# Recurrent gate products moved to scaled fp16 halves: start-up scale computation, operand splits, and rescheduled seeding and projection

A Trainium2 kernel in raw Bass, reviewed for correctness before it was run.

## The reference

~~~python
import numpy as np
import jax
import jax.numpy as jnp
def _softmax(x, axis=-1):
    return jax.nn.softmax(x, axis=axis)
def _gelu(x):
    return jax.nn.gelu(x, approximate=True)
def _silu(x):
    return jax.nn.silu(x)
def _sigmoid(x):
    return jax.nn.sigmoid(x)
def _layernorm(x, axis=-1, eps=1e-05):
    m = jnp.mean(x, axis=axis, keepdims=True)
    v = jnp.var(x, axis=axis, keepdims=True)
    return (x - m) / jnp.sqrt(v + eps)
def _scatter_add(tgt, idx, src, axis=0):
    return tgt.at[idx].add(src)
def _segment_sum(src, seg, n):
    return jax.ops.segment_sum(src, seg, n)
kernel_name = 'mk_cond_resid_d1_seqx_r4_1c1c8f'
def setup_inputs(seed: int=0):
    np.random.seed(seed)
    _w = jnp.asarray
    def _rec_inputs():
        import jax
        import jax.numpy as jnp
        _rk = jax.random.key(seed)
        x = 4.136e-05 + 0.9999 * jax.random.normal(jax.random.fold_in(_rk, 1), (128, 64, 256), jnp.float32)
        _lenS = 64 - jax.random.randint(jax.random.fold_in(_rk, 7), (128,), 0, max(1, 64 // 4) + 1, jnp.int32)
        _lenS2 = 64 - jax.random.randint(jax.random.fold_in(_rk, 8), (128,), 0, max(1, 64 // 4) + 1, jnp.int32)
        cond_1024 = -0.00608245 + 1.00131 * jax.random.normal(jax.random.fold_in(_rk, 11), (128, 256), jnp.float32)
        return (x, cond_1024)
    x, cond_1024 = _rec_inputs()
    def _L0_cond_setup():
        import jax, jax.numpy as jnp
        import numpy as np
        B, T, D_IN, V_IN, E = (64, 128, 256, 256, 256)
        key = jax.random.key(seed)
        ks = jax.random.split(key, 16)
        s = 0.01
        return {'video': jax.random.normal(ks[0], (B, V_IN), jnp.float32), 'seq': jax.random.normal(ks[1], (B, T, D_IN), jnp.float32), 'W_z': jax.random.normal(ks[2], (D_IN, E), jnp.float32) * s, 'U_z': jax.random.normal(ks[3], (E, E), jnp.float32) * s, 'C_z': jax.random.normal(ks[4], (V_IN, E), jnp.float32) * s, 'b_z': jnp.zeros((E,), jnp.float32), 'W_r': jax.random.normal(ks[5], (D_IN, E), jnp.float32) * s, 'U_r': jax.random.normal(ks[6], (E, E), jnp.float32) * s, 'C_r': jax.random.normal(ks[7], (V_IN, E), jnp.float32) * s, 'b_r': jnp.zeros((E,), jnp.float32), 'W': jax.random.normal(ks[8], (D_IN, E), jnp.float32) * s, 'U': jax.random.normal(ks[9], (E, E), jnp.float32) * s, 'C': jax.random.normal(ks[10], (V_IN, E), jnp.float32) * s, 'b': jnp.zeros((E,), jnp.float32)}
    _L0_cond_all = _L0_cond_setup()
    _L0_cond_in = {k: v for k, v in _L0_cond_all.items() if k in ('W_z', 'U_z', 'C_z', 'b_z', 'W_r', 'U_r', 'C_r', 'b_r', 'W', 'U', 'C', 'b')}
    del _L0_cond_all
    return {'x': x, 'cond_1024': cond_1024, 'L0_cond_W_z': _L0_cond_in['W_z'], 'L0_cond_U_z': _L0_cond_in['U_z'], 'L0_cond_C_z': _L0_cond_in['C_z'], 'L0_cond_b_z': _L0_cond_in['b_z'], 'L0_cond_W_r': _L0_cond_in['W_r'], 'L0_cond_U_r': _L0_cond_in['U_r'], 'L0_cond_C_r': _L0_cond_in['C_r'], 'L0_cond_b_r': _L0_cond_in['b_r'], 'L0_cond_W': _L0_cond_in['W'], 'L0_cond_U': _L0_cond_in['U'], 'L0_cond_C': _L0_cond_in['C'], 'L0_cond_b': _L0_cond_in['b']}
def reference(x, cond_1024, L0_cond_W_z, L0_cond_U_z, L0_cond_C_z, L0_cond_b_z, L0_cond_W_r, L0_cond_U_r, L0_cond_C_r, L0_cond_b_r, L0_cond_W, L0_cond_U, L0_cond_C, L0_cond_b):
    import jax
    import jax.numpy as jnp
    def _L0_cond_ref(video, seq, W_z, U_z, C_z, b_z, W_r, U_r, C_r, b_r, W, U, C, b):
        import jax, jax.numpy as jnp
        import numpy as np
        B, T, D_IN, V_IN, E = (64, 128, 256, 256, 256)
        vz = video @ C_z + b_z
        vr = video @ C_r + b_r
        vh = video @ C + b
        xz = jnp.einsum('btd,de->bte', seq, W_z)
        xr = jnp.einsum('btd,de->bte', seq, W_r)
        xh = jnp.einsum('btd,de->bte', seq, W)
        def step(h, xs):
            xzt, xrt, xht = xs
            z = jax.nn.sigmoid(xzt + h @ U_z + vz)
            r = jax.nn.sigmoid(xrt + h @ U_r + vr)
            hh = jnp.tanh(xht + r * h @ U + vh)
            h_new = (1.0 - z) * h + z * hh
            return (h_new, h_new)
        h0 = jnp.zeros((seq.shape[0], U.shape[0]), seq.dtype)
        xs = (jnp.swapaxes(xz, 0, 1), jnp.swapaxes(xr, 0, 1), jnp.swapaxes(xh, 0, 1))
        _, out_t = jax.lax.scan(step, h0, xs)
        return jnp.swapaxes(out_t, 0, 1)
    x = x + _L0_cond_ref(cond_1024, x, L0_cond_W_z, L0_cond_U_z, L0_cond_C_z, L0_cond_b_z, L0_cond_W_r, L0_cond_U_r, L0_cond_C_r, L0_cond_b_r, L0_cond_W, L0_cond_U, L0_cond_C, L0_cond_b)
    return x
_drawn_inputs = setup_inputs
def setup_inputs(seed=0):
    import zlib
    import numpy as np
    out = dict(_drawn_inputs(seed))
    spreads = {'L0_cond_b_z': (0.0, 0.8), 'L0_cond_b_r': (0.0, 2.0), 'L0_cond_b': (0.0, 0.1)}
    factors = {'L0_cond_W_z': 7.153,
     'L0_cond_U_z': 45.033,
     'L0_cond_C_z': 8.0,
     'L0_cond_W_r': 25.469,
     'L0_cond_U_r': 64.0,
     'L0_cond_C_r': 8.0,
     'L0_cond_U': 4.04}
    for name, (base, spread) in spreads.items():
        noise = np.random.default_rng([zlib.crc32(name.encode()), seed]).standard_normal(out[name].shape)
        drawn = base * np.exp(spread * noise) if base else spread * noise
        out[name] = jnp.asarray(drawn.astype(out[name].dtype))
    for name, factor in factors.items():
        out[name] = (out[name] * factor).astype(out[name].dtype)
    return out
~~~

## The kernel before

This version passed the check below.

~~~python
from contextlib import ExitStack
import concourse.bass as bass
from concourse import mybir
ALU = mybir.AluOpType
ACT = mybir.ActivationFunctionType
F32 = mybir.dt.float32
F32R = mybir.dt.float32r
P = 128
NC = 2
PAIR = 2
RING = 4
R, H, Z = 0, 1, 2
TILES = [(R, 0), (H, 0), (R, 1), (H, 1), (Z, 0), (Z, 1)]
def gated_recurrence(nc, x, cond, Wz, Uz, Cz, bz, Wr, Ur, Cr, br, W, U, C, b, out):
    B, T, D = x.shape
    E = U.shape[1]
    PAIRS = T // PAIR
    TURNS = PAIRS // RING
    assert B == P and D == NC * P and E == NC * P and TURNS * RING * PAIR == T
    Ws, Us, Cs, bs = (Wr, W, Wz), (Ur, U, Uz), (Cr, C, Cz), (br, b, bz)
    with ExitStack() as ctx:
        def sb(name, shape, dt=F32):
            return ctx.enter_context(nc.sbuf_tensor(name, shape, dt))
        def pb(name, shape):
            return ctx.enter_context(nc.psum_tensor(name, shape, F32))
        def sem(name):
            return ctx.enter_context(nc.semaphore(name))
        w_raw = sb("w_raw", [P, 3, NC, E])
        w_hi = sb("w_hi", [P, 3, NC, E], F32R)
        w_lo = sb("w_lo", [P, 3, NC, E], F32R)
        u = sb("u", [P, 3, NC, E])
        c_w = sb("c_w", [P, 3, NC, E])
        bias = sb("bias", [P, 3, NC])
        cond_sb = sb("cond_sb", [B, NC * P])
        cond_t = sb("cond_t", [P, NC, B])
        ident = sb("ident", [P, P])
        v = sb("v", [P, len(TILES), PAIR, B])
        x_ring = sb("x_ring", [B, RING, PAIR, D])
        y_ring = sb("y_ring", [B, RING, PAIR, E])
        xt_hi = sb("xt_hi", [P, 2, NC, PAIR * B], F32R)
        xt_lo = sb("xt_lo", [P, 2, NC, PAIR * B], F32R)
        h = sb("h", [P, 2, NC, B])
        r = sb("r", [P, NC, B])
        z = sb("z", [P, NC, B])
        rh = sb("rh", [P, NC, B])
        hh = sb("hh", [P, NC, B])
        zhh = sb("zhh", [P, NC, B])
        zh = sb("zh", [P, NC, B])
        pre = [[pb(f"pre{s}{k}", [P, 2, PAIR, B]) for k in range(3)] for s in range(2)]
        x_ps = pb("x_ps", [P, NC, PAIR * B])
        y_ps = pb("y_ps", [P, 2, E])
        def tile_of(s, i):
            return pre[s][i // 2][:, i % 2]
        def pre_of(s, gate, m):
            return tile_of(s, TILES.index((gate, m)))
        u_loaded = sem("u_loaded")
        w_loaded = sem("w_loaded")
        cond_loaded = sem("cond_loaded")
        x_loaded = [sem(f"x_loaded{k}") for k in range(RING)]
        y_stored = [sem(f"y_stored{k}") for k in range(RING)]
        zeroed = sem("zeroed")
        ident_ready = sem("ident_ready")
        h0_ready = sem("h0_ready")
        w_hi_ready = sem("w_hi_ready")
        w_lo_ready = sem("w_lo_ready")
        banks_marked = sem("banks_marked")
        cond_turned = sem("cond_turned")
        cond_t_ready = sem("cond_t_ready")
        v_summed = sem("v_summed")
        v_ready = sem("v_ready")
        seeded = sem("seeded")
        x_turned = sem("x_turned")
        xt_hi_ready = sem("xt_hi_ready")
        xt_lo_ready = sem("xt_lo_ready")
        r_summed = sem("r_summed")
        z_summed = sem("z_summed")
        hh_summed = sem("hh_summed")
        r_ready = sem("r_ready")
        z_ready = sem("z_ready")
        hh_ready = sem("hh_ready")
        rh_ready = sem("rh_ready")
        zh_ready = sem("zh_ready")
        zhh_ready = sem("zhh_ready")
        h_ready = sem("h_ready")
        h_turned = sem("h_turned")
        y_ready = sem("y_ready")
        def turns(eng, body):
            with eng.Fori(0, TURNS - 1) as i:
                body(i * RING, i, False)
            body((TURNS - 1) * RING, TURNS - 1, True)
        block = ctx.enter_context(nc.Block())
        @block.sync
        def _(sp):
            def load_pair(pair, slot):
                sp.dma_start(x_ring[:, slot], x[:, bass.ds(pair * PAIR, PAIR), :]).then_inc(x_loaded[slot], 16)
            sp.dma_start(cond_sb[:], cond).then_inc(cond_loaded, 16)
            sp.dma_start(x_ring[:, 0], x[:, 0:PAIR, :]).then_inc(x_loaded[0], 16)
            for g in range(3):
                sp.dma_start(w_raw[:, g], Ws[g].rearrange("(k p) e -> p k e", p=P)).then_inc(w_loaded, 16)
            for k in range(1, RING):
                load_pair(k, k)
            for g in range(3):
                sp.dma_start(u[:, g], Us[g].rearrange("(k p) e -> p k e", p=P)).then_inc(u_loaded, 16)
            def body(pair0, turn, last):
                for k in range(RING):
                    sp.wait_ge(y_ready, PAIR * (pair0 + k + 1) + 1)
                    sp.dma_start(out[:, bass.ds((pair0 + k) * PAIR, PAIR), :], y_ring[:, k]).then_inc(y_stored[k], 16)
                    if not last:
                        load_pair(pair0 + k + RING, k)
            turns(sp, body)
            for k in range(RING):
                sp.wait_ge(y_stored[k], 16 * TURNS)
        @block.gpsimd
        def _(pool):
            nc.gpsimd.memset(ident[:], 0.0).then_inc(zeroed, 1)
            pool.wait_ge(zeroed, 1)
            nc.gpsimd.affine_select(out=ident[:], in_=ident[:], compare_op=ALU.not_equal, fill=1.0, base=0,
                                    pattern=[[-1, P]], channel_multiplier=1).then_inc(ident_ready, 1)
        @block.tensor
        def _(pe):
            def turn_x(pair, s, slot, turn):
                pe.wait_ge(x_loaded[slot], 16 * (turn + 1))
                if not (isinstance(pair, int) and pair == 0):
                    pe.wait_ge(xt_lo_ready, NC * pair)
                for c in range(NC):
                    for j in range(PAIR):
                        mm = nc.tensor.transpose(x_ps[:, c, j * B:(j + 1) * B],
                                                 x_ring[:, slot, j, c * P:(c + 1) * P], ident[:])
                mm.then_inc(x_turned, 1)
            def project(pair, s, tiles):
                for i in tiles:
                    g, m = TILES[i]
                    cols = slice(m * P, (m + 1) * P)
                    pe.wait_ge(seeded, len(TILES) * pair + 2 * (i // 2) + 2)
                    if i == 0:
                        pe.wait_ge(xt_hi_ready, pair + 1)
                    dst = tile_of(s, i)
                    for k in range(NC):
                        nc.tensor.matmul(dst, w_hi[:, g, k, cols], xt_hi[:, s, k], start=False, stop=False,
                                         skip_group_check=True)
                        nc.tensor.matmul(dst, w_lo[:, g, k, cols], xt_hi[:, s, k], start=False, stop=False,
                                         skip_group_check=True)
                    if i == 0:
                        pe.wait_ge(xt_lo_ready, NC * (pair + 1))
                    for k in range(NC):
                        nc.tensor.matmul(dst, w_hi[:, g, k, cols], xt_lo[:, s, k], start=False, stop=False,
                                         skip_group_check=True)
            def times_u(g, s, j, moving, k, m):
                return nc.tensor.matmul(pre_of(s, g, m)[:, j], u[:, g, k, m * P:(m + 1) * P], moving,
                                        start=False, stop=(k == NC - 1), skip_group_check=True)
            def turn_h(t, par):
                pe.wait_ge(y_ready, t)
                pe.wait_ge(h_ready, NC * (t + 1))
                for c in range(NC):
                    mm = nc.tensor.transpose(y_ps[:, par, c * P:(c + 1) * P], h[:, par, c], ident[:])
                mm.then_inc(h_turned, 1)
            pe.wait_ge(w_hi_ready, 1)
            for s in range(2):
                for k in range(3):
                    mm = nc.tensor.matmul(pre[s][k][:], w_hi[:, 0, 0, 0:P], w_hi[:, 0], start=True, stop=True)
            mm.then_inc(banks_marked, 1)
            pe.wait_ge(ident_ready, 1)
            pe.wait_ge(cond_loaded, 16 * 7)
            for c in range(NC):
                mm = nc.tensor.transpose(x_ps[:, c, 0:B], cond_sb[:, c * P:(c + 1) * P], ident[:])
            mm.then_inc(cond_turned, 1)
            pe.wait_ge(cond_t_ready, 1)
            for i, (g, m) in enumerate(TILES):
                if i >= 2:
                    pe.wait_ge(v_ready, i - 1)
                for k in range(NC):
                    mm = nc.tensor.matmul(y_ps[:, 0, 0:B], c_w[:, g, k, m * P:(m + 1) * P], cond_t[:, k],
                                          start=(k == 0), stop=(k == NC - 1)) if i % 2 == 0 else \
                        nc.tensor.matmul(x_ps[:, 0, 0:B], c_w[:, g, k, m * P:(m + 1) * P], cond_t[:, k],
                                         start=(k == 0), stop=(k == NC - 1))
                mm.then_inc(v_summed, 1)
            pe.wait_ge(v_ready, len(TILES))
            turn_x(0, 0, 0, 0)
            turn_x(1, 1, 1, 0)
            pe.wait_ge(w_lo_ready, 1)
            project(0, 0, range(len(TILES)))
            pe.wait_ge(u_loaded, 48)
            def body(pair0, turn, last):
                for q in range(RING):
                    pair, s = pair0 + q, q % 2
                    for j in range(PAIR):
                        t, old = PAIR * pair + j, (j + 1) % 2
                        for k in range(NC):
                            pe.wait_ge(h_ready, NC * t + k + 1)
                            for m in range(NC):
                                mm = times_u(R, s, j, h[:, old, k], k, m)
                                if k == NC - 1:
                                    mm.then_inc(r_summed, 1)
                        for m in range(NC):
                            for k in range(NC):
                                mm = times_u(Z, s, j, h[:, old, k], k, m)
                        mm.then_inc(z_summed, 1)
                        for k in range(NC):
                            pe.wait_ge(rh_ready, NC * t + k + 1)
                            for m in range(NC):
                                if k == 0 and m == 1:
                                    pe.wait_ge(r_ready, NC * t + 2)
                                mm = times_u(H, s, j, rh[:, k], k, m)
                                if k == NC - 1:
                                    mm.then_inc(hh_summed, 1)
                        turn_h(t, old)
                        if j == 0 and not (last and q >= RING - 2):
                            turn_x(pair + 2, s, (q + 2) % RING, turn + (q + 2) // RING)
                        if not (last and q == RING - 1):
                            half = len(TILES) // PAIR
                            project(pair + 1, 1 - s, range(j * half, (j + 1) * half))
            turns(pe, body)
            turn_h(T, (T - 1) % 2)
        @block.scalar
        def _(act):
            def seed(pair, s, tiles):
                for i in tiles:
                    nc.scalar.copy(tile_of(s, i), v[:, i]).then_inc(seeded, 1)
            def take_xt_hi(pair, s):
                act.wait_ge(x_turned, pair + 1)
                if not (isinstance(pair, int) and pair < 2):
                    act.wait_ge(r_summed, NC * PAIR * (pair - 2) + 1)
                nc.scalar.copy(xt_hi[:, s], x_ps[:]).then_inc(xt_hi_ready, 1)
            for g in range(3):
                act.dma_start(c_w[:, g], Cs[g].rearrange("(k p) e -> p k e", p=P)).then_inc(cond_loaded, 16)
            for g in range(3):
                act.dma_start(bias[:, g], bs[g].rearrange("(k p) -> p k", p=P),
                              allow_slow_non_contiguous=True).then_inc(cond_loaded, 16)
            act.wait_ge(cond_turned, 1)
            nc.scalar.copy(cond_t[:], x_ps[:, :, 0:B]).then_inc(cond_t_ready, 1)
            for i, (g, m) in enumerate(TILES):
                act.wait_ge(v_summed, i + 1)
                src = y_ps[:, 0, 0:B] if i % 2 == 0 else x_ps[:, 0, 0:B]
                for j in range(PAIR):
                    op = nc.scalar.activation(v[:, i, j], src, ACT.Identity, bias=bias[:, g, m:m + 1])
                op.then_inc(v_ready, 1)
            act.wait_ge(v_ready, len(TILES))
            act.wait_ge(banks_marked, 1)
            seed(0, 0, range(len(TILES)))
            take_xt_hi(0, 0)
            take_xt_hi(1, 1)
            def body(pair0, turn, last):
                for q in range(RING):
                    pair, s = pair0 + q, q % 2
                    more = not (last and q == RING - 1)
                    for j in range(PAIR):
                        t = PAIR * pair + j
                        for m in range(NC):
                            act.wait_ge(r_summed, NC * t + m + 1)
                            nc.scalar.activation(r[:, m], pre_of(s, R, m)[:, j], ACT.Sigmoid).then_inc(r_ready, 1)
                        act.wait_ge(z_summed, t + 1)
                        nc.scalar.activation(z[:], pre[s][2][:, :, j], ACT.Sigmoid).then_inc(z_ready, 1)
                        if more:
                            seed(pair + 1, 1 - s, (0, 1) if j == 0 else (4, 5))
                        for m in range(NC):
                            act.wait_ge(hh_summed, NC * t + m + 1)
                            nc.scalar.activation(hh[:, m], pre_of(s, H, m)[:, j], ACT.Tanh).then_inc(hh_ready, 1)
                        if more and j == 0:
                            seed(pair + 1, 1 - s, (2, 3))
                        if j == 0 and not (last and q >= RING - 2):
                            take_xt_hi(pair + 2, s)
            turns(act, body)
        @block.vector
        def _(dve):
            def take_xt_lo(pair, s, c):
                dve.wait_ge(xt_hi_ready, pair + 1)
                nc.vector.tensor_tensor(xt_lo[:, s, c], x_ps[:, c], xt_hi[:, s, c].bitcast(F32),
                                        ALU.subtract).then_inc(xt_lo_ready, 1)
            def make_y(t, par, slot, j):
                dve.wait_ge(h_turned, t + 1)
                nc.vector.tensor_tensor(y_ring[:, slot, j], y_ps[:, par], x_ring[:, slot, j],
                                        ALU.add).then_inc(y_ready, 1)
            dve.wait_ge(w_loaded, 48)
            nc.vector.tensor_copy(w_hi[:], w_raw[:]).then_inc(w_hi_ready, 1)
            dve.wait_ge(w_hi_ready, 1)
            nc.vector.tensor_tensor(w_lo[:], w_raw[:], w_hi[:].bitcast(F32), ALU.subtract).then_inc(w_lo_ready, 1)
            take_xt_lo(0, 0, 0)
            take_xt_lo(0, 0, 1)
            take_xt_lo(1, 1, 0)
            take_xt_lo(1, 1, 1)
            dve.wait_ge(x_loaded[RING - 1], 16)
            for m in range(NC):
                nc.vector.memset(h[:, 1, m], 0.0).then_inc(h_ready, 1)
            def body(pair0, turn, last):
                for q in range(RING):
                    pair, s = pair0 + q, q % 2
                    for j in range(PAIR):
                        t, old, new = PAIR * pair + j, (j + 1) % 2, j
                        for m in range(NC):
                            dve.wait_ge(r_ready, NC * t + m + 1)
                            nc.vector.tensor_tensor(rh[:, m], r[:, m], h[:, old, m], ALU.mult).then_inc(rh_ready, 1)
                        dve.wait_ge(z_ready, t + 1)
                        nc.vector.scalar_tensor_tensor(out=zh[:], in0=z[:], scalar=1.0, in1=h[:, old],
                                                       op0=ALU.subtract, op1=ALU.mult).then_inc(zh_ready, 1)
                        if j == 1 and not (last and q >= RING - 2):
                            take_xt_lo(pair + 2, s, 0)
                            take_xt_lo(pair + 2, s, 1)
                        for m in range(NC):
                            dve.wait_ge(hh_ready, NC * t + m + 1)
                            nc.vector.tensor_tensor(zhh[:, m], z[:, m], hh[:, m], ALU.mult).then_inc(zhh_ready, 1)
                        dve.wait_ge(zh_ready, t + 1)
                        for m in range(NC):
                            dve.wait_ge(zhh_ready, NC * t + m + 1)
                            nc.vector.tensor_tensor(h[:, new, m], zhh[:, m], zh[:, m],
                                                    ALU.subtract).then_inc(h_ready, 1)
                        if j == 1:
                            dve.wait_ge(y_stored[q], 16 * turn)
                        make_y(t, old, q if j == 1 else (q - 1) % RING, old)
            turns(dve, body)
            make_y(T, 1, RING - 1, 1)
_INS = ["x", "cond_1024"] + [f"L0_cond_{n}" for n in ("W_z", "U_z", "C_z", "b_z", "W_r", "U_r", "C_r", "b_r", "W", "U", "C", "b")]
def kernel(**inputs):
    import numpy as np
    import concourse.bacc as bacc
    from concourse.bass_utils import run_bass_kernel_spmd
    nc = bacc.Bacc("TRN2", target_bir_lowering=False, num_devices=1)
    arrays, args = {}, []
    for name in _INS:
        a = np.ascontiguousarray(inputs[name])
        arrays[f"in_{name}"] = a
        args.append(nc.dram_tensor(f"in_{name}", a.shape, mybir.dt.from_np(a.dtype), kind="ExternalInput").ap())
    out = nc.dram_tensor("out", inputs["x"].shape, F32, kind="ExternalOutput").ap()
    gated_recurrence(nc, *args, out)
    r = run_bass_kernel_spmd(nc, [arrays], core_ids=[0])
    return r.results[0]["out"]
~~~

## The change

The recurrent products for the reset and update gates now run as fp16 matmuls: `u` is split into `u_hi` and `u_lo`, and the state, kept at 2^12 times its value, into `h_hi` and `h_lo`. Power-of-two scales are found on the chip from the largest magnitude of each `U` and applied to the input weights, biases and conditioning sums. The activations undo the scales through their `scale` operand. Seeds and projections of the next pair are also moved to fill TensorE's waits.

~~~diff
--- before.py
+++ after.py
@@ -4,21 +4,28 @@
 ALU = mybir.AluOpType
 ACT = mybir.ActivationFunctionType
 F32 = mybir.dt.float32
 F32R = mybir.dt.float32r
+F16 = mybir.dt.float16
+I32 = mybir.dt.int32
 P = 128
 NC = 2
 PAIR = 2
 RING = 4
-R, H, Z = 0, 1, 2
+R, Z, H = 0, 1, 2
 TILES = [(R, 0), (H, 0), (R, 1), (H, 1), (Z, 0), (Z, 1)]
+TILES_OF_STEP = [(0, 1, 2), (3, 4, 5)]
+STATE_BITS = 12
+STATE = float(2**STATE_BITS)
+U_BITS_MAX = 22
+F32_BIAS, F32_MANTISSA, U_TOP = 127, 23, 14
 def gated_recurrence(nc, x, cond, Wz, Uz, Cz, bz, Wr, Ur, Cr, br, W, U, C, b, out):
     B, T, D = x.shape
     E = U.shape[1]
     PAIRS = T // PAIR
     TURNS = PAIRS // RING
     assert B == P and D == NC * P and E == NC * P and TURNS * RING * PAIR == T
-    Ws, Us, Cs, bs = (Wr, W, Wz), (Ur, U, Uz), (Cr, C, Cz), (br, b, bz)
+    Ws, Us, Cs, bs = (Wr, Wz, W), (Ur, Uz, U), (Cr, Cz, C), (br, bz, b)
     with ExitStack() as ctx:
         def sb(name, shape, dt=F32):
             return ctx.enter_context(nc.sbuf_tensor(name, shape, dt))
         def pb(name, shape):
@@ -28,10 +35,20 @@
         w_raw = sb("w_raw", [P, 3, NC, E])
         w_hi = sb("w_hi", [P, 3, NC, E], F32R)
         w_lo = sb("w_lo", [P, 3, NC, E], F32R)
         u = sb("u", [P, 3, NC, E])
+        u_hi = sb("u_hi", [P, 2, NC, E], F16)
+        u_lo = sb("u_lo", [P, 2, NC, E], F16)
+        u_max = sb("u_max", [P, 2])
+        u_max_t = sb("u_max_t", [2, 1])
+        u_max_diag = sb("u_max_diag", [2, 2])
+        ones = sb("ones", [2, P])
+        exponent = sb("exponent", [P, 2], I32)
+        fields = sb("fields", [P, 3, 3], I32)
+        scales = sb("scales", [P, 3, 3], I32)
         c_w = sb("c_w", [P, 3, NC, E])
         bias = sb("bias", [P, 3, NC])
+        bias_scaled = sb("bias_scaled", [P, 3, NC])
         cond_sb = sb("cond_sb", [B, NC * P])
         cond_t = sb("cond_t", [P, NC, B])
         ident = sb("ident", [P, P])
         v = sb("v", [P, len(TILES), PAIR, B])
@@ -39,8 +56,10 @@
         y_ring = sb("y_ring", [B, RING, PAIR, E])
         xt_hi = sb("xt_hi", [P, 2, NC, PAIR * B], F32R)
         xt_lo = sb("xt_lo", [P, 2, NC, PAIR * B], F32R)
         h = sb("h", [P, 2, NC, B])
+        h_hi = sb("h_hi", [P, NC, B], F16)
+        h_lo = sb("h_lo", [P, NC, B], F16)
         r = sb("r", [P, NC, B])
         z = sb("z", [P, NC, B])
         rh = sb("rh", [P, NC, B])
         hh = sb("hh", [P, NC, B])
@@ -48,8 +67,11 @@
         zh = sb("zh", [P, NC, B])
         pre = [[pb(f"pre{s}{k}", [P, 2, PAIR, B]) for k in range(3)] for s in range(2)]
         x_ps = pb("x_ps", [P, NC, PAIR * B])
         y_ps = pb("y_ps", [P, 2, E])
+        def scale_of(what, g):
+            return scales[:, what, g:g + 1].bitcast(F32)
+        OF_U, OF_SUM, BACK = range(3)
         def tile_of(s, i):
             return pre[s][i // 2][:, i % 2]
         def pre_of(s, gate, m):
             return tile_of(s, TILES.index((gate, m)))
@@ -81,8 +103,21 @@
         rh_ready = sem("rh_ready")
         zh_ready = sem("zh_ready")
         zhh_ready = sem("zhh_ready")
         h_ready = sem("h_ready")
+        ones_ready = sem("ones_ready")
+        bias_scaled_ready = sem("bias_scaled_ready")
+        u_split = sem("u_split")
+        scales_ready = sem("scales_ready")
+        field_ready = sem("field_ready")
+        exponent_ready = sem("exponent_ready")
+        u_max_spread = sem("u_max_spread")
+        u_max_diag_ready = sem("u_max_diag_ready")
+        u_max_t_ready = sem("u_max_t_ready")
+        u_max_turned = sem("u_max_turned")
+        u_max_ready = sem("u_max_ready")
+        h_lo_ready = sem("h_lo_ready")
+        h_hi_ready = sem("h_hi_ready")
         h_turned = sem("h_turned")
         y_ready = sem("y_ready")
         def turns(eng, body):
             with eng.Fori(0, TURNS - 1) as i:
@@ -144,11 +179,11 @@
                         pe.wait_ge(xt_lo_ready, NC * (pair + 1))
                     for k in range(NC):
                         nc.tensor.matmul(dst, w_hi[:, g, k, cols], xt_lo[:, s, k], start=False, stop=False,
                                          skip_group_check=True)
-            def times_u(g, s, j, moving, k, m):
-                return nc.tensor.matmul(pre_of(s, g, m)[:, j], u[:, g, k, m * P:(m + 1) * P], moving,
-                                        start=False, stop=(k == NC - 1), skip_group_check=True)
+            def times_u(g, s, j, weights, moving, k, m, last):
+                return nc.tensor.matmul(pre_of(s, g, m)[:, j], weights[:, g, k, m * P:(m + 1) * P], moving[:, k],
+                                        start=False, stop=last, skip_group_check=True)
             def turn_h(t, par):
                 pe.wait_ge(y_ready, t)
                 pe.wait_ge(h_ready, NC * (t + 1))
                 for c in range(NC):
@@ -164,8 +199,14 @@
             for c in range(NC):
                 mm = nc.tensor.transpose(x_ps[:, c, 0:B], cond_sb[:, c * P:(c + 1) * P], ident[:])
             mm.then_inc(cond_turned, 1)
             pe.wait_ge(cond_t_ready, 1)
+            pe.wait_ge(u_max_ready, 2)
+            nc.tensor.transpose(y_ps[0:2, 0, 0:P], u_max[:], ident[:]).then_inc(u_max_turned, 1)
+            pe.wait_ge(u_max_diag_ready, 1)
+            pe.wait_ge(ones_ready, 1)
+            nc.tensor.matmul(y_ps[:, 0, 0:2], ones[:], u_max_diag[:], start=True, stop=True).then_inc(u_max_spread, 1)
+            pe.wait_ge(exponent_ready, 1)
             for i, (g, m) in enumerate(TILES):
                 if i >= 2:
                     pe.wait_ge(v_ready, i - 1)
                 for k in range(NC):
@@ -176,40 +217,49 @@
                 mm.then_inc(v_summed, 1)
             pe.wait_ge(v_ready, len(TILES))
             turn_x(0, 0, 0, 0)
             turn_x(1, 1, 1, 0)
-            pe.wait_ge(w_lo_ready, 1)
+            pe.wait_ge(w_lo_ready, 3)
             project(0, 0, range(len(TILES)))
-            pe.wait_ge(u_loaded, 48)
+            pe.wait_ge(u_split, 4)
             def body(pair0, turn, last):
                 for q in range(RING):
                     pair, s = pair0 + q, q % 2
+                    more = not (last and q == RING - 1)
                     for j in range(PAIR):
                         t, old = PAIR * pair + j, (j + 1) % 2
-                        for k in range(NC):
-                            pe.wait_ge(h_ready, NC * t + k + 1)
-                            for m in range(NC):
-                                mm = times_u(R, s, j, h[:, old, k], k, m)
-                                if k == NC - 1:
-                                    mm.then_inc(r_summed, 1)
-                        for m in range(NC):
+                        for g in (R, Z):
                             for k in range(NC):
-                                mm = times_u(Z, s, j, h[:, old, k], k, m)
+                                if g == R:
+                                    pe.wait_ge(h_hi_ready, NC * t + k + 1)
+                                for m in range(NC):
+                                    times_u(g, s, j, u_hi, h_hi, k, m, False)
+                                    times_u(g, s, j, u_lo, h_hi, k, m, False)
+                        for g in (R, Z):
+                            for k in range(NC):
+                                if g == R:
+                                    pe.wait_ge(h_lo_ready, NC * t + k + 1)
+                                for m in range(NC):
+                                    mm = times_u(g, s, j, u_hi, h_lo, k, m, k == NC - 1)
+                                    if g == R and k == NC - 1:
+                                        mm.then_inc(r_summed, 1)
                         mm.then_inc(z_summed, 1)
+                        order = TILES_OF_STEP[j]
+                        if more:
+                            project(pair + 1, 1 - s, order[:1])
                         for k in range(NC):
                             pe.wait_ge(rh_ready, NC * t + k + 1)
                             for m in range(NC):
                                 if k == 0 and m == 1:
                                     pe.wait_ge(r_ready, NC * t + 2)
-                                mm = times_u(H, s, j, rh[:, k], k, m)
+                                mm = times_u(H, s, j, u, rh, k, m, k == NC - 1)
                                 if k == NC - 1:
                                     mm.then_inc(hh_summed, 1)
                         turn_h(t, old)
                         if j == 0 and not (last and q >= RING - 2):
                             turn_x(pair + 2, s, (q + 2) % RING, turn + (q + 2) // RING)
-                        if not (last and q == RING - 1):
-                            half = len(TILES) // PAIR
-                            project(pair + 1, 1 - s, range(j * half, (j + 1) * half))
+                        if more:
+                            project(pair + 1, 1 - s, order[1:])
             turns(pe, body)
             turn_h(T, (T - 1) % 2)
         @block.scalar
         def _(act):
@@ -225,20 +275,24 @@
                 act.dma_start(c_w[:, g], Cs[g].rearrange("(k p) e -> p k e", p=P)).then_inc(cond_loaded, 16)
             for g in range(3):
                 act.dma_start(bias[:, g], bs[g].rearrange("(k p) -> p k", p=P),
                               allow_slow_non_contiguous=True).then_inc(cond_loaded, 16)
+            nc.scalar.preload_act_table(ACT.Sigmoid)
             act.wait_ge(cond_turned, 1)
             nc.scalar.copy(cond_t[:], x_ps[:, :, 0:B]).then_inc(cond_t_ready, 1)
+            act.wait_ge(bias_scaled_ready, 3)
             for i, (g, m) in enumerate(TILES):
                 act.wait_ge(v_summed, i + 1)
                 src = y_ps[:, 0, 0:B] if i % 2 == 0 else x_ps[:, 0, 0:B]
                 for j in range(PAIR):
-                    op = nc.scalar.activation(v[:, i, j], src, ACT.Identity, bias=bias[:, g, m:m + 1])
+                    op = nc.scalar.activation(v[:, i, j], src, ACT.Identity, bias=bias_scaled[:, g, m:m + 1],
+                                              scale=scale_of(OF_SUM, g))
                 op.then_inc(v_ready, 1)
             act.wait_ge(v_ready, len(TILES))
             act.wait_ge(banks_marked, 1)
             seed(0, 0, range(len(TILES)))
             take_xt_hi(0, 0)
+            seed(1, 1, (0, 1))
             take_xt_hi(1, 1)
             def body(pair0, turn, last):
                 for q in range(RING):
                     pair, s = pair0 + q, q % 2
@@ -246,18 +300,23 @@
                     for j in range(PAIR):
                         t = PAIR * pair + j
                         for m in range(NC):
                             act.wait_ge(r_summed, NC * t + m + 1)
-                            nc.scalar.activation(r[:, m], pre_of(s, R, m)[:, j], ACT.Sigmoid).then_inc(r_ready, 1)
+                            nc.scalar.activation(r[:, m], pre_of(s, R, m)[:, j], ACT.Sigmoid,
+                                                 scale=scale_of(BACK, R)).then_inc(r_ready, 1)
                         act.wait_ge(z_summed, t + 1)
-                        nc.scalar.activation(z[:], pre[s][2][:, :, j], ACT.Sigmoid).then_inc(z_ready, 1)
-                        if more:
-                            seed(pair + 1, 1 - s, (0, 1) if j == 0 else (4, 5))
+                        nc.scalar.activation(z[:], pre[s][2][:, :, j], ACT.Sigmoid,
+                                             scale=scale_of(BACK, Z)).then_inc(z_ready, 1)
+                        if j == 0 and more:
+                            seed(pair + 1, 1 - s, (2, 3))
                         for m in range(NC):
                             act.wait_ge(hh_summed, NC * t + m + 1)
-                            nc.scalar.activation(hh[:, m], pre_of(s, H, m)[:, j], ACT.Tanh).then_inc(hh_ready, 1)
-                        if more and j == 0:
-                            seed(pair + 1, 1 - s, (2, 3))
+                            nc.scalar.activation(hh[:, m], pre_of(s, H, m)[:, j], ACT.Tanh,
+                                                 scale=1.0 / STATE).then_inc(hh_ready, 1)
+                        if j == 0 and more:
+                            seed(pair + 1, 1 - s, (4, 5))
+                        if j == 1 and not (last and q >= RING - 2):
+                            seed(pair + 2, s, (0, 1))
                         if j == 0 and not (last and q >= RING - 2):
                             take_xt_hi(pair + 2, s)
             turns(act, body)
         @block.vector
@@ -267,21 +326,68 @@
                 nc.vector.tensor_tensor(xt_lo[:, s, c], x_ps[:, c], xt_hi[:, s, c].bitcast(F32),
                                         ALU.subtract).then_inc(xt_lo_ready, 1)
             def make_y(t, par, slot, j):
                 dve.wait_ge(h_turned, t + 1)
-                nc.vector.tensor_tensor(y_ring[:, slot, j], y_ps[:, par], x_ring[:, slot, j],
-                                        ALU.add).then_inc(y_ready, 1)
+                nc.vector.scalar_tensor_tensor(out=y_ring[:, slot, j], in0=y_ps[:, par], scalar=1.0 / STATE,
+                                               in1=x_ring[:, slot, j], op0=ALU.mult, op1=ALU.add).then_inc(y_ready, 1)
+            nc.vector.memset(ones[:], 1.0).then_inc(ones_ready, 1)
+            dve.wait_ge(u_loaded, 48)
+            for g in (R, Z):
+                nc.vector.tensor_reduce(u_max[:, g:g + 1], u[:, g], mybir.AxisListType.XY, ALU.max,
+                                        apply_absolute_value=True).then_inc(u_max_ready, 1)
+            dve.wait_ge(u_max_turned, 1)
+            nc.vector.tensor_reduce(u_max_t[:], y_ps[0:2, 0, 0:P], mybir.AxisListType.X,
+                                    ALU.max).then_inc(u_max_t_ready, 1)
+            dve.wait_ge(u_max_t_ready, 1)
+            nc.vector.tensor_scalar(u_max_diag[:], ident[0:2, 0:2], u_max_t[:, 0:1], None,
+                                    ALU.mult).then_inc(u_max_diag_ready, 1)
+            dve.wait_ge(u_max_spread, 1)
+            nc.vector.tensor_single_scalar(exponent[:], y_ps[:, 0, 0:2].bitcast(I32), F32_MANTISSA,
+                                           ALU.logical_shift_right).then_inc(exponent_ready, 1)
+            dve.wait_ge(exponent_ready, 1)
+            nc.vector.tensor_scalar(fields[:, OF_U, 0:2], exponent[:], -1, U_TOP + 2 * F32_BIAS, ALU.mult,
+                                    ALU.add).then_inc(field_ready, 1)
+            nc.vector.memset(fields[:, OF_U, H:H + 1], F32_BIAS).then_inc(field_ready, 1)
+            dve.wait_ge(field_ready, 2)
+            nc.vector.tensor_single_scalar(fields[:, OF_U], fields[:, OF_U], F32_BIAS + U_BITS_MAX,
+                                           ALU.min).then_inc(field_ready, 1)
+            dve.wait_ge(field_ready, 3)
+            nc.vector.tensor_single_scalar(fields[:, OF_SUM], fields[:, OF_U], STATE_BITS,
+                                           ALU.add).then_inc(field_ready, 1)
+            nc.vector.tensor_scalar(fields[:, BACK], fields[:, OF_U], -1, 2 * F32_BIAS - STATE_BITS, ALU.mult,
+                                    ALU.add).then_inc(field_ready, 1)
+            dve.wait_ge(field_ready, 5)
+            nc.vector.tensor_single_scalar(scales[:], fields[:], F32_MANTISSA,
+                                           ALU.logical_shift_left).then_inc(scales_ready, 1)
+            dve.wait_ge(scales_ready, 1)
+            dve.wait_ge(cond_loaded, 16 * 7)
+            for g in range(3):
+                nc.vector.tensor_scalar(bias_scaled[:, g], bias[:, g], scale_of(OF_SUM, g), None,
+                                        ALU.mult).then_inc(bias_scaled_ready, 1)
             dve.wait_ge(w_loaded, 48)
-            nc.vector.tensor_copy(w_hi[:], w_raw[:]).then_inc(w_hi_ready, 1)
-            dve.wait_ge(w_hi_ready, 1)
-            nc.vector.tensor_tensor(w_lo[:], w_raw[:], w_hi[:].bitcast(F32), ALU.subtract).then_inc(w_lo_ready, 1)
+            for g in range(3):
+                nc.vector.tensor_scalar(w_hi[:, g], w_raw[:, g], scale_of(OF_SUM, g), None,
+                                        ALU.mult).then_inc(w_hi_ready, 1)
+            for g in range(3):
+                dve.wait_ge(w_hi_ready, g + 1)
+                nc.vector.scalar_tensor_tensor(out=w_lo[:, g], in0=w_raw[:, g], scalar=scale_of(OF_SUM, g),
+                                               in1=w_hi[:, g].bitcast(F32), op0=ALU.mult,
+                                               op1=ALU.subtract).then_inc(w_lo_ready, 1)
+            for g in (R, Z):
+                nc.vector.tensor_scalar(u_hi[:, g], u[:, g], scale_of(OF_U, g), None, ALU.mult).then_inc(u_split, 1)
+            for g in (R, Z):
+                dve.wait_ge(u_split, g + 1)
+                nc.vector.scalar_tensor_tensor(out=u_lo[:, g], in0=u[:, g], scalar=scale_of(OF_U, g),
+                                               in1=u_hi[:, g], op0=ALU.mult, op1=ALU.subtract).then_inc(u_split, 1)
             take_xt_lo(0, 0, 0)
             take_xt_lo(0, 0, 1)
             take_xt_lo(1, 1, 0)
             take_xt_lo(1, 1, 1)
             dve.wait_ge(x_loaded[RING - 1], 16)
             for m in range(NC):
                 nc.vector.memset(h[:, 1, m], 0.0).then_inc(h_ready, 1)
+                nc.vector.memset(h_hi[:, m], 0.0).then_inc(h_hi_ready, 1)
+                nc.vector.memset(h_lo[:, m], 0.0).then_inc(h_lo_ready, 1)
             def body(pair0, turn, last):
                 for q in range(RING):
                     pair, s = pair0 + q, q % 2
                     for j in range(PAIR):
@@ -296,14 +402,22 @@
                             take_xt_lo(pair + 2, s, 0)
                             take_xt_lo(pair + 2, s, 1)
                         for m in range(NC):
                             dve.wait_ge(hh_ready, NC * t + m + 1)
-                            nc.vector.tensor_tensor(zhh[:, m], z[:, m], hh[:, m], ALU.mult).then_inc(zhh_ready, 1)
+                            nc.vector.scalar_tensor_tensor(out=zhh[:, m], in0=z[:, m], scalar=STATE, in1=hh[:, m],
+                                                           op0=ALU.mult, op1=ALU.mult).then_inc(zhh_ready, 1)
                         dve.wait_ge(zh_ready, t + 1)
                         for m in range(NC):
                             dve.wait_ge(zhh_ready, NC * t + m + 1)
+                            nc.vector.tensor_tensor(h_hi[:, m], zhh[:, m], zh[:, m],
+                                                    ALU.subtract).then_inc(h_hi_ready, 1)
+                        for m in range(NC):
                             nc.vector.tensor_tensor(h[:, new, m], zhh[:, m], zh[:, m],
                                                     ALU.subtract).then_inc(h_ready, 1)
+                        for m in range(NC):
+                            dve.wait_ge(h_ready, NC * (t + 1) + m + 1)
+                            nc.vector.tensor_tensor(h_lo[:, m], h[:, new, m], h_hi[:, m],
+                                                    ALU.subtract).then_inc(h_lo_ready, 1)
                         if j == 1:
                             dve.wait_ge(y_stored[q], 16 * turn)
                         make_y(t, old, q if j == 1 else (q - 1) % RING, old)
             turns(dve, body)
~~~

## The check

The check is the build for the chip, then a run in the instruction-level simulator with its race detector on. The run must end, and the outputs must be finite and agree with the reference within bounds. The ways it can end:

A. it passes
B. a data race: two accesses to the same memory (SBUF, PSUM or DRAM) that nothing orders, a PSUM bank conflict among them
C. a semaphore race: a wait that different increments can meet, or an increment or clear that is not ordered with a wait and can change what the wait sees
D. deadlock or hang: instructions wait on each other for ever, whether the build finds the cycle, the simulator stops, or the run times out
E. NaN or inf turns up in an output or on the way
F. wrong values: finite, but they differ from the reference by more than the check allows
G. a read of memory that was never written or still holds another tile's data, or an access out of bounds
H. the build refuses the kernel: no space, an operand or instruction that the hardware rules do not allow, or a check of the builder such as low-precision accumulation
I. the chip stops the program with an error

## The review, before the run

**Start-up order across engines (least trusted).** The scales now depend on TensorE, and `w_hi` now depends on the scales. The streams from their first instruction are as follows.

- DVE writes `ones`, waits `u_loaded` 48, reduces `u` into `u_max` (raising `u_max_ready` to 2), then meets `dve.wait_ge(u_max_turned, 1)`. Everything else on DVE comes later: `exponent`, `fields`, `scales`, `bias_scaled`, and then `nc.vector.tensor_scalar(w_hi[:, g], ...).then_inc(w_hi_ready, 1)`.
- PE still opens with the untouched `pe.wait_ge(w_hi_ready, 1)`, ahead of the six bank-marking matmuls that read `w_hi[:, 0]`. After it come `ident_ready`, the cond transposes, `cond_t_ready` and `u_max_ready` 2. Only then comes the transpose with `.then_inc(u_max_turned, 1)`.

`u_max_turned` has one producer, which sits behind the `w_hi_ready` wait on PE. `w_hi_ready` has one producer, which sits behind the `u_max_turned` wait on DVE. Both semaphores stay at 0.

In the old version DVE wrote `w_hi` straight after `w_loaded` 48, so PE's opening wait was harmless. The diff hunks skip the lines from `turn_h`'s transpose through `pe.wait_ge(cond_loaded, 16 * 7)`, so that wait has not moved.

Nothing reorders around it. These are hand-written per-engine streams, and the Trainium skill's TensorE page says matmuls stay in program order, with only weight loads pulled ahead.

The other engines cannot break the cycle. ACT waits on `cond_turned`, which is behind the same PE wait. SP finishes its loads and waits on `y_ready`. GpSimd ends after `ident`.

**The rest, supposing start-up completed.**
- `y_ps` during scale finding: PE's spread matmul waits `u_max_diag_ready`, which follows DVE's read of the transpose. The conditioning sums wait `exponent_ready`. Safe.
- `ident` on DVE is covered through `u_max_turned`, because PE waited `ident_ready`.
- `cond_loaded` 112 equals one cond, three `c_w` and three bias loads. `field_ready` counts to 2, 3 and 5 match its increments. `u_split` reaches 4 and `w_lo_ready` reaches 3.
- `seeded`: pair 0 gives 6 and `seed(1, 1, (0, 1))` gives 8. Each trip then adds tiles (2,3) and (4,5) of the next pair and (0,1) of the one after. `len(TILES) * pair + 2 * (i // 2) + 2` matches that order, including the last turn.
- `seed(pair + 2, s, (0, 1))` follows both Tanh reads at `j == 1`, so PE has finished with `pre[s][0]`.
- `h_hi` and `h_lo` are rewritten after `hh_ready`. That implies PE passed both gate groups that read them.
- `pre` banks: R0 is read before H0 is written, through `rh_ready`. R1 is protected by `r_ready` at `NC * t + 2`.
- Layout: eight one-bank PSUM tensors, as before; SBUF use is small. The gate renumbering is consistent across `Ws`, `Us`, `Cs`, `bs` and `TILES`.

**Numerics.** The field is 268 − E, so the largest scaled `U` is below 2^15, inside fp16. The state is at most 4096 in magnitude. `BACK` is 242 − field, the exact inverse of field + 12. H uses 4096 and `1.0 / STATE`, and `make_y` divides by `STATE`. The dropped lo×lo product is small.

**Build.** New forms are the int32 shifts, `apply_absolute_value`, `preload_act_table` and a bitcast scale pointer. They look ordinary, though a builder refusal cannot be excluded.

The Trainium skill's page on debugging hangs puts an unsatisfiable set of semaphore waits first among kernel-level causes, and this is one. No race, NaN or unwritten read arises before the engines stop.

A 3%, B 1%, C 1%, D 88%, E 1%, F 1%, G 1%, H 4%, I 0%.

Forecast: D

## The result

The version deadlocked.

~~~text
DeadlockException: Deadlock detected!
simulate(): machine quiescent with 27 timeline(s) still parked — deadlock:
  core 0 I-1392: parked on SemWait { wait: SyncWait { sync_type: semaphore, id: 117, ant_name: Some("cond_turned"), wait_mode: sem_ge_imm, wait_value: Some(1), wait_reg: None }, receive_overhead_ns: 8 }
  core 0 I-1394: parked on DeviceAcquire { device: Engine { engine: Activation, component: WAIT_STAGE }, role: OTHER, parts: DeviceParts { mask: 65535, mode: 0 } }
  core 0 I-1760: parked on SemWait { wait: SyncWait { sync_type: semaphore, id: 144, ant_name: Some("u_max_turned"), wait_mode: sem_ge_imm, wait_value: Some(1), wait_reg: None }, receive_overhead_ns: 7 }
  core 0 I-1762: parked on DeviceAcquire { device: Engine { engine: DVE, component: WAIT_STAGE }, role: OTHER, parts: DeviceParts { mask: 65535, mode: 0 } }
  core 0 I-1764: parked on DeviceAcquire { device: Engine { engine: DVE, component: WAIT_STAGE }, role: OTHER, parts: DeviceParts { mask: 65535, mode: 0 } }
  core 0 I-1766: parked on DeviceAcquire { device: Engine { engine: DVE, component: WAIT_STAGE }, role: OTHER, parts: DeviceParts { mask: 65535, mode: 0 } }
  core 0 I-1767: parked on DeviceAcquire { device: Engine { engine: DVE, component: WAIT_STAGE }, role: OTHER, parts: DeviceParts { mask: 65535, mode: 0 } }
  core 0 I-1769: parked on DeviceAcquire { device: Engine { engine: DVE, component: WAIT_STAGE }, role: OTHER, parts: DeviceParts { mask: 65535, mode: 0 } }
  core 0 I-176: parked on DeviceAcquire { device: Engine { engine: PE, component: WAIT_STAGE }, role: OTHER, parts: DeviceParts { mask: 65535, mode: 0 } }
  core 0 I-176: parked on SemWait { wait: SyncWait { sync_type: semaphore, id: 114, ant_name: Some("w_hi_ready"), wait_mode: sem_ge_imm, wait_value: Some(1), wait_reg: None }, receive_overhead_ns: 29 }
  core 0 I-1771: parked on DeviceAcquire { device: Engine { engine: DVE, component: WAIT_STAGE }, role: OTHER, parts: DeviceParts { mask: 65535, mode: 0 } }
  core 0 I-1772: parked on DeviceAcquire { device: Engine { engine: DVE, component: WAIT_STAGE }, role: OTHER, parts: DeviceParts { mask: 65535, mode: 0 } }
  core 0 I-1774: parked on DeviceAcquire { device: Engine { engine: DVE, component: WAIT_STAGE }, role: OTHER, parts: DeviceParts { mask: 65535, mode: 0 } }
  core 0 I-177: parked on DeviceAcquire { device: Engine { engine: PE, component: WAIT_STAGE }, role: OTHER, parts: DeviceParts { mask: 65535, mode: 0 } }
  core 0 I-178: parked on DeviceAcquire { device: Engine { engine: PE, component: WAIT_STAGE }, role: OTHER, parts: DeviceParts { mask: 65535, mode: 0 } }
[cut]
~~~

## The repair

A later version passed the same check. Against the failing version:

~~~diff
--- before.py
+++ after.py
@@ -51,6 +51,7 @@
         cond_sb = sb("cond_sb", [B, NC * P])
         cond_t = sb("cond_t", [P, NC, B])
         ident = sb("ident", [P, P])
+        blank = sb("blank", [P, 2 * PAIR * B], F16)
         v = sb("v", [P, len(TILES), PAIR, B])
         x_ring = sb("x_ring", [B, RING, PAIR, D])
         y_ring = sb("y_ring", [B, RING, PAIR, E])
@@ -104,6 +105,7 @@
         zh_ready = sem("zh_ready")
         zhh_ready = sem("zhh_ready")
         h_ready = sem("h_ready")
+        blank_ready = sem("blank_ready")
         ones_ready = sem("ones_ready")
         bias_scaled_ready = sem("bias_scaled_ready")
         u_split = sem("u_split")
@@ -189,10 +191,10 @@
                 for c in range(NC):
                     mm = nc.tensor.transpose(y_ps[:, par, c * P:(c + 1) * P], h[:, par, c], ident[:])
                 mm.then_inc(h_turned, 1)
-            pe.wait_ge(w_hi_ready, 1)
+            pe.wait_ge(blank_ready, 1)
             for s in range(2):
                 for k in range(3):
-                    mm = nc.tensor.matmul(pre[s][k][:], w_hi[:, 0, 0, 0:P], w_hi[:, 0], start=True, stop=True)
+                    mm = nc.tensor.matmul(pre[s][k][:], blank[:, 0:P], blank[:], start=True, stop=True)
             mm.then_inc(banks_marked, 1)
             pe.wait_ge(ident_ready, 1)
             pe.wait_ge(cond_loaded, 16 * 7)
@@ -315,6 +317,7 @@
                         if j == 0 and more:
                             seed(pair + 1, 1 - s, (4, 5))
                         if j == 1 and not (last and q >= RING - 2):
+                            act.wait_ge(hh_ready, NC * (t + 1))
                             seed(pair + 2, s, (0, 1))
                         if j == 0 and not (last and q >= RING - 2):
                             take_xt_hi(pair + 2, s)
@@ -329,6 +332,7 @@
                 dve.wait_ge(h_turned, t + 1)
                 nc.vector.scalar_tensor_tensor(out=y_ring[:, slot, j], in0=y_ps[:, par], scalar=1.0 / STATE,
                                                in1=x_ring[:, slot, j], op0=ALU.mult, op1=ALU.add).then_inc(y_ready, 1)
+            nc.vector.memset(blank[:], 0.0).then_inc(blank_ready, 1)
             nc.vector.memset(ones[:], 1.0).then_inc(ones_ready, 1)
             dve.wait_ge(u_loaded, 48)
             for g in (R, Z):
~~~

## Which parts matter

Each of these was run through the same check:

- only the part of the repair at lines 54 to 54 (from `v = sb("v", [P, len(TILES), PAIR, B])`) of the failing version: deadlocked, as before
- only the part of the repair at lines 107 to 107 (from `ones_ready = sem("ones_ready")`) of the failing version: deadlocked, as before
- only the part of the repair at lines 318 to 318 (from `seed(pair + 2, s, (0, 1))`) of the failing version: deadlocked, as before
- the repair without its part at lines 192 to 195 (from `pe.wait_ge(w_hi_ready, 1)`) of the failing version: deadlocked, as before
- the repair without its part at lines 318 to 318 (from `seed(pair + 2, s, (0, 1))`) of the failing version: failed with a data race ("RaceCondition: Single-core race (core 0) / WRITE(pre00) without proper synchronization with prior op READ(pre00) which is Activation instruction #43, but this WRITE is only synchronized with Activation instructions through #41. / Prior Instruction I-1481 : ACT Activation wait:S[hh_summed]>=R[Activation_tmp_1468] out=[dt.float32@hh_set:[[256, 128], [1, 128]]] in=[dt.float32@pre00_set+384:[[512, 128], [1, 128]], 0, 0.000244140625, 0] func=ActivationFunctionType.Tanh  update:S[hh_ready]++1")
- the repair without its part at lines 332 to 332 (from `nc.vector.memset(ones[:], 1.0).then_inc(ones_ready, 1)`) of the failing version: deadlocked, as before

## Why

**The cycle.** It is closed by two waits, one on TensorE and one on VectorE.

- TensorE's first statement that matters is `pe.wait_ge(w_hi_ready, 1)`, ahead of the six bank-marking matmuls. After those come the `ident_ready` and `cond_loaded` waits, the cond transposes that raise `cond_turned`, and the wait on `cond_t_ready`. Then comes `pe.wait_ge(u_max_ready, 2)`, and only then the transpose of `u_max` with `.then_inc(u_max_turned, 1)`.
- VectorE reduces `u` into `u_max` and stops at `dve.wait_ge(u_max_turned, 1)`. The `exponent`, `fields`, `scales` and `bias_scaled` steps follow, and only then the three writes of `w_hi` with `.then_inc(w_hi_ready, 1)`.

So TensorE's earlier wait needs VectorE's later increment, and VectorE's earlier wait needs TensorE's later increment. Each semaphore has no other producer, and both stay at 0.

Before the change, `w_hi` was a copy that needed only `w_loaded`, so TensorE's opening wait was harmless. The change made `w_hi` a product of a scale that TensorE helps to find, and left that wait where it was.

**The message.** I-176 is parked on `w_hi_ready` and I-1760 on `u_max_turned`. I-1392, parked on `cond_turned`, is ScalarE at its first wait. It is a victim, since the cond transposes also lie behind TensorE's wait. Most of the `DeviceAcquire` lines fit instructions queued behind these; one carries I-176's own id, which nothing shown explains. The list is cut.

**What cures it.** The bank-marking matmuls now read `blank`, which VectorE zeroes before its first wait and announces through `blank_ready`. TensorE then passes its opening wait without any scale. The product's value does not matter, because `seed` overwrites the banks. The matmuls themselves do matter: the Trainium skill's PSUM page says only TensorE changes the written bits, and the later `start=False` matmuls need them set in order to add to a seed. This is a true cure, because the dependency is gone.

Four parts work together: the buffer, the semaphore, the memset, and the changed TensorE lines. Without the changed TensorE lines the kernel deadlocks, and without the memset it deadlocks too; by the code, TensorE would then wait on a `blank_ready` that nothing raises. The buffer alone or the semaphore alone changes nothing.

**A second fault behind the first.** `act.wait_ge(hh_ready, NC * (t + 1))` has nothing to do with the deadlock: alone it still deadlocks. Yet without it the rest of the repair fails with a data race on `pre00`.

The prior read is at `pre00_set+384`. With `[P, 2, PAIR, B]` and B = 128, that is 1·256 + 1·128: tile 1, `(H, 0)`, at `j == 1`. This is the Tanh for `m = 0`. `seed(pair + 2, s, (0, 1))` rewrites that tile on ScalarE soon afterwards. The only wait between the two is the `m = 1` wait on `hh_summed`, which TensorE raises without regard to this step's Tanhs. Hence the write is ordered only through #41, while the read is #43.

The count `NC * (t + 1)` covers every Tanh through step t, so the wait orders the read before the write. Before the change, tiles (0, 1) were seeded after the next step's `z_summed`, which follows these Tanhs through `hh_ready` and `h_ready`.

**Not settled.** Moving the bank-marking matmuls to a later place in TensorE's stream instead was not run.

## On a chip

The deadlock would stop a chip too: by the code, each engine's own stream waits for a semaphore whose only producer lies behind the other engine's wait. For the race on `pre00` nothing shown measures whether a ScalarE write can overtake the earlier ScalarE read on a chip, so its harm there is open.

## The review in hindsight

The forecast and the cause were right. The deciding step was to list each engine's statements from the first one and to see that the TensorE wait on `w_hi_ready` lay in lines the diff did not touch, while its producer had moved behind `u_max_turned`.

There is one real flaw. Under the parts supposed sound, the review says: "`seed(pair + 2, s, (0, 1))` follows both Tanh reads at `j == 1`, so PE has finished with `pre[s][0]`." That settles TensorE, but it takes ScalarE's program order as enough to order the Tanh reads before the seed's write. With the deadlock cured and no wait added, the run reports the `m = 0` Tanh read and a write to `pre00` as a race.

The code gave the hint. It waits on an engine's own semaphores elsewhere, as in `act.wait_ge(v_ready, len(TILES))` before the seeds read `v`, and `dve.wait_ge(zh_ready, t + 1)`. The new seed had no such wait, and no semaphore that ScalarE waited on between the Tanh and the seed depended on that Tanh's increment of `hh_ready`. The review's statement that no race arises before the engines stop still holds.

## What to carry to other kernels

When a start-up value gains a dependency on another engine, search that engine's stream for earlier waits on anything made from the value, including waits in lines the diff leaves alone. A dummy matmul that only marks banks should read an operand that needs nothing beyond its own initialisation, and wait for that. When a write is moved earlier on the engine that last read the same tile, look for a semaphore that carries that read's completion back to the engine; program order alone was reported as a race here.
